# A change to a kernel

A Trainium2 kernel in Tile for eight cores. Each change is traced through the code before it is run; then its result is given, and at the end why.

## The inputs

From the reference program:

~~~python
kernel_name = 'mk_macaron_d1_jaxref_r4_a2a419'
~~~

The reference program's inputs, by name, type and shape, before any split over the cores:

~~~text
L0_attn_x: bfloat16 [4, 2048, 256]
L0_attn_Wq: bfloat16 [256, 256]
L0_attn_bq: bfloat16 [256]
L0_attn_Wk: bfloat16 [256, 256]
L0_attn_bk: bfloat16 [256]
L0_attn_Wv: bfloat16 [256, 256]
L0_attn_bv: bfloat16 [256]
L0_attn_Wo: bfloat16 [256, 256]
L0_attn_bo: bfloat16 [256]
L0_ffn_router_w: bfloat16 [256, 8]
L0_ffn_w1: bfloat16 [256, 1024]
L0_ffn_b1: bfloat16 [1024]
L0_ffn_w2: bfloat16 [1024, 256]
L0_ffn_b2: bfloat16 [256]
~~~

## The kernel

This version passes the check below.

~~~python
import numpy as np
import ml_dtypes
import concourse.bass as bass
import concourse.tile as tile
from concourse import mybir
from concourse.libnrt import PhysicalAddress, logical_to_physical_core_id
from concourse.kernels.custom_comms.operand import get_peer_info
ACT = mybir.ActivationFunctionType
ALU = mybir.AluOpType
AX = mybir.AxisListType
F32 = mybir.dt.float32
BF = mybir.dt.bfloat16
ET = mybir.EngineType
P = 128
D = 256
NH = 16
NT = 8
CT = 4
CW = CT * P
NF = 8
SCALE = 0.25
EPS = 1e-5
GC0 = 0.7978845608028654
GC1 = 0.044715
HOLD = 1.001
PE_COLS = 1800
SHIFT = 20.0
TINY = 1e-36
SUM_MIN = 1e-30
SUM_MAX = 1e33
def input_shard_spec():
    return {"L0_attn_x": (("core_a", "core_b"), "hbm", None)}
def _constants():
    half = 8
    inv = 1.0 / 10000.0 ** (np.arange(half, dtype=np.float32) / half)
    ang = np.outer(np.arange(2048, dtype=np.float32), inv)
    ang = np.concatenate([ang, ang], axis=-1)
    cs = np.concatenate([np.cos(ang), np.sin(ang)], axis=-1).astype(np.float32)
    table = np.zeros((8, 4, 32, 1024), np.float32)
    for r in range(8):
        own = cs[(r % 2) * 1024 : (r % 2 + 1) * 1024]
        own = own.reshape(P, NT, 32).transpose(2, 1, 0).reshape(32, 1024)
        table[r] = own
    ident = np.eye(P, dtype=np.float32).astype(ml_dtypes.bfloat16)
    fold = np.zeros((P, P), np.float32)
    for p in range(P):
        for m in range(P):
            if p // 32 == m // 32 and p % 16 == m % 16:
                fold[p, m] = 1.0
    fold = fold.astype(ml_dtypes.bfloat16)
    sel = np.zeros((P, 68), np.float32)
    for j in range(4):
        for d in range(16):
            sel[32 * j + d, 16 * j + d] = 1.0
        sel[32 * j + 16, 64 + j] = 1.0
    return table.reshape(1024, 1024), np.concatenate([ident, fold, sel.astype(ml_dtypes.bfloat16)], axis=1)
def _route(arm, dst_rank):
    rank = arm.logical % 8
    base = arm.logical - rank
    phys = logical_to_physical_core_id(base + dst_rank, arm.pa.node_id)
    info = get_peer_info(arm.pa, PhysicalAddress.from_phys(phys, node_id=arm.pa.node_id))
    return info.peer_pid, info.peer_routing_id, info.peer_dma_mask
def kernel(tc, ins, outs):
    nc = tc.nc
    table_np, mats_np = _constants()
    d_table = nc.inline_tensor(table_np, name="rope_table")
    d_mats = nc.inline_tensor(mats_np, name="mats_bf")
    pid = nc.sync.partition_id()
    x_in = ins["L0_attn_x"][0].rearrange("(p n) d -> p n d", n=NT)
    out_view = outs[0].rearrange("b (h p n) d -> (b h) p n d", h=2, n=NT)
    import contextlib
    with contextlib.ExitStack() as es:
        cp = es.enter_context(tc.sbuf_pool(name="const", bufs=1))
        wp = es.enter_context(tc.sbuf_pool(name="work", bufs=2))
        ptp = es.enter_context(tc.sbuf_pool(name="pt", bufs=6))
        ps_s = es.enter_context(tc.psum_pool(name="ps_s", bufs=3))
        ps_a = es.enter_context(tc.psum_pool(name="ps_a", bufs=1))
        ps_m = es.enter_context(tc.psum_pool(name="ps_m", bufs=1))
        def ctile(shape, dt, name):
            return cp.tile(shape, dt, name=name, tag=name)
        def pmisc(shape, dt, name):
            return ps_m.tile(shape, dt, name=name, tag="misc")
        def pacc(shape, dt, name):
            return ps_a.tile(shape, dt, name=name, tag="acc")
        def pbig(shape, dt, name):
            return ps_s.tile(shape, dt, name=name, tag="s")
        xp = [ctile([P, CT, D], BF, f"x{c}") for c in range(2)]
        wraw = {k: ctile([P, 2, D], BF, f"raw{k}") for k in ("Wk", "Wq", "Wv", "Wo")}
        mats = ctile([P, 2 * P + 68], BF, "mats")
        ident, fold, sel = mats[:, 0:P], mats[:, P : 2 * P], mats[:, 2 * P :]
        w1 = ctile([P, 2, 1024], BF, "w1")
        w2 = ctile([P, NF, D], BF, "w2")
        b1r = ctile([NF, P], BF, "b1r")
        blk = ctile([NF, NF, P], BF, "blk")
        rw = ctile([P, 2, 8], BF, "rw")
        rope = ctile([P, 1024], F32, "rope")
        rows = ctile([1, 5, D], BF, "rows")
        def wview(k):
            return ins[k].rearrange("(c p) f -> p c f", p=P)
        nc.sync.dma_start(out=xp[0][:, 0:2, :], in_=x_in[:, 0:2, :])
        nc.scalar.dma_start(out=xp[0][:, 2:4, :], in_=x_in[:, 2:4, :])
        nc.sync.dma_start(out=mats[:], in_=d_mats[:, :])
        nc.scalar.dma_start(out=wraw["Wk"][:], in_=wview("L0_attn_Wk"))
        nc.sync.dma_start(out=wraw["Wq"][:], in_=wview("L0_attn_Wq"))
        nc.scalar.dma_start(out=w1[:], in_=wview("L0_ffn_w1"))
        nc.sync.dma_start(out=b1r[:], in_=ins["L0_ffn_b1"][:].rearrange("(t p) -> t p", p=P))
        nc.sync.dma_start(out=rw[:], in_=wview("L0_ffn_router_w"))
        nc.sync.dma_start(out=wraw["Wv"][:], in_=wview("L0_attn_Wv"))
        nc.sync.dma_start(out=wraw["Wo"][:], in_=wview("L0_attn_Wo"))
        nc.sync.dma_start(out=xp[1][:], in_=x_in[:, CT:, :])
        nc.sync.dma_start(out=w2[:], in_=wview("L0_ffn_w2"))
        nc.sync.dma_start(out=rope[:], in_=d_table[bass.ds(pid * P, P), :])
        for i, k in enumerate(["L0_ffn_b2", "L0_attn_bq", "L0_attn_bk", "L0_attn_bv", "L0_attn_bo"]):
            nc.gpsimd.dma_start(out=rows[0:1, i, :], in_=ins[k][:].unsqueeze(0))
        warm = ctile([P, CW], BF, "warm")
        nc.vector.memset(warm[:], 0.0)
        ones = ctile([1, CW], BF, "ones")
        nc.vector.memset(ones[:], 1.0)
        nhalf = ctile([P, CT], F32, "nhalf")
        nc.gpsimd.memset(nhalf[:], -0.5)
        va = [ctile([P, CT, NH, 32], BF, f"va{c}") for c in range(4)]
        kT = [ctile([P, 4, CW], BF, f"kT{c}") for c in range(4)]
        qT = [ctile([P, 4, CW], BF, f"qT{c}") for c in range(2)]
        b1 = ctile([P, NF], F32, "b1")
        wT = {}
        bqk = {k: ctile([P, 4], F32, f"P{k}") for k in ("bq", "bk")}
        bvb = ctile([P, D], F32, "bvb")
        x1 = [ctile([P, CT, D], F32, f"x1_{c}") for c in range(2)]
        x2 = ctile([P, NT, D], F32, "x2")
        part = [ctile([P, CW], F32, f"part{g}") for g in range(4)]
        recs = ctile([P, 4, NT, 4], F32, "recs")
        lim = ctile([P, 4], F32, "lim")
        onec = ctile([P, 1], F32, "onec")
        nc.gpsimd.memset(onec[:], 1.0)
        okc = ctile([1, 1], F32, "okc")
        oks = ctile([1, 8, 1], F32, "oks")
        bad = ctile([1, 1], mybir.dt.int32, "bad")
        euler = ctile([P, 1, 8], F32, "euler")
        nc.gpsimd.memset(euler[:], float(np.e))
        def ln_pair_stats(src, a, b, mv, st, tag, stats=True):
            r = wp.tile([P, 2], F32, name=f"rs{tag}{a}", tag="rs", bufs=6)
            for t in range(a, b) if stats else ():
                nc.vector.bn_stats(st[:, t, :], src[:, t, :])
            for t in range(a, b):
                nc.vector.bn_aggr(mv[:, t, :], st[:, t, :])
            (nc.vector if b - a == 1 else nc.gpsimd).tensor_scalar(r[:, : b - a], mv[:, a:b, 1], EPS, None, op0=ALU.add)
            nc.gpsimd.tensor_tensor(r[:, : b - a], r[:, : b - a], nhalf[:, : b - a], op=ALU.pow)
            return r
        def ln_pair_norm(src, dst, a, b, mv, r):
            for t in range(a, b):
                nc.vector.tensor_scalar(dst[:, t, :], src[:, t, :], mv[:, t, 0:1], r[:, t - a : t - a + 1],
                                  op0=ALU.subtract, op1=ALU.mult)
        def safe_sums():
            flat = recs[:].rearrange("p g t j -> p (g t j)")
            nc.vector.tensor_reduce(lim[:, 0:1], flat, axis=AX.X, op=ALU.min)
            nc.vector.tensor_reduce(lim[:, 1:2], flat, axis=AX.X, op=ALU.max)
            nc.vector.tensor_scalar(lim[:, 2:3], lim[:, 0:1], 1.0 / SUM_MAX, None, op0=ALU.is_ge)
            nc.vector.scalar_tensor_tensor(lim[:, 3:4], lim[:, 1:2], 1.0 / SUM_MIN, lim[:, 2:3],
                                           op0=ALU.is_le, op1=ALU.mult)
        def ln_gen(src, dst, n, tag, before=None, between=None):
            st = wp.tile([P, CT, 6], F32, name=f"st{tag}", tag="st")
            mv = wp.tile([P, CT, 2], F32, name=f"mv{tag}", tag="mv")
            rs = []
            for a in range(0, n, 2):
                b = min(a + 2, n)
                if before is not None:
                    for t in range(a, b):
                        before(t)
                rs.append(ln_pair_stats(src, a, b, mv, st, tag))
                yield 99
            if between is not None:
                between()
            for i, a in enumerate(range(0, n, 2)):
                ln_pair_norm(src, dst, a, min(a + 2, n), mv, rs[i])
                yield 99
        def layernorm(*args, **kw):
            run(ln_gen(*args, **kw))
        work = [0]
        def mm(out, lhsT, rhs, **kw):
            work[0] += rhs.free_size() * rhs.partition_size() // P
            nc.tensor.matmul(out, lhsT=lhsT, rhs=rhs, **kw)
        def tr(out, src, idn):
            work[0] += P
            nc.tensor.transpose(out, src, idn)
        def transpose_gen(src, n, tag, out, pool=None, copy=None):
            w = n * P
            dst = wp.tile([P, 2, w], BF, name=f"tT{tag}", tag=f"tT{n}")
            ps = (pool or pmisc)([P, 2, w], BF, f"tp{tag}")
            for t in range(n):
                if t == 2:
                    yield HOLD
                for c in range(2):
                    tr(ps[:, c, t * P : (t + 1) * P], src[:, t, c * P : (c + 1) * P], ident)
            (copy or nc.vector.tensor_copy)(dst[:], ps[:])
            out.append(dst)
            yield 99
        def transposed(*args, **kw):
            out = []
            run(transpose_gen(*args, out, **kw))
            return out[0]
        def router_mm(xnT, n, tag, lp):
            for t in range(n):
                for c in range(2):
                    mm(lp[:, t, :], lhsT=xnT[:, c, t * P : (t + 1) * P], rhs=rw[:, c, :],
                       start=(c == 0), stop=(c == 1))
            top = wp.tile([P, CT, 8], F32, name=f"rt{tag}", tag="rt")
            d = wp.tile([P, CT, 2], F32, name=f"rd{tag}", tag="rd")
            for t in range(n):
                nc.vector.max(top[:, t, :], lp[:, t, :])
            nc.vector.tensor_tensor(d[:, :n], top[:, :n, 0:2], top[:, :n, 0:1].to_broadcast([P, n, 2]), op=ALU.subtract)
            nc.gpsimd.tensor_tensor(d[:, :n], euler[:, :, 0:2].to_broadcast([P, n, 2]), d[:, :n], op=ALU.pow)
            return d
        def router_w(d, n, tag):
            z = wp.tile([P, CT, 1], F32, name=f"rz{tag}", tag="rz")
            w = wp.tile([P, CT, 1], F32, name=f"rw{tag}", tag="rwt", bufs=4)
            nc.vector.tensor_tensor(z[:, :n], d[:, :n, 0:1], d[:, :n, 1:2], op=ALU.add)
            nc.vector.reciprocal(z[:, :n], z[:, :n])
            nc.vector.scalar_tensor_tensor(d[:, :n], d[:, :n], 0.5, z[:, :n].to_broadcast([P, n, 2]),
                                           op0=ALU.mult, op1=ALU.mult)
            nc.vector.tensor_tensor(w[:, :n], d[:, :n, 0:1], d[:, :n, 1:2], op=ALU.add)
            return w
        def router_last(xnT, lp):
            top = wp.tile([P, 8], F32, name="toplast", tag="toplast", bufs=1)
            d = wp.tile([P, 4], F32, name="dlast", tag="dlast", bufs=1)
            for c in range(2):
                mm(lp[:, 0, :], lhsT=xnT[:, c, :], rhs=rw[:, c, :], start=(c == 0), stop=(c == 1))
            nc.vector.max(top[:], lp[:, 0, :])
            nc.vector.tensor_scalar(d[:, 0:2], top[:, 0:2], top[:, 0:1], None, op0=ALU.subtract)
            nc.gpsimd.tensor_tensor(d[:, 0:2], euler[:, 0, 0:2], d[:, 0:2], op=ALU.pow)
            return d
        def router_last_w(d):
            nc.vector.tensor_scalar(d[:, 2:3], d[:, 0:1], d[:, 1:2], 2.0, op0=ALU.add, op1=ALU.mult)
            nc.vector.reciprocal(d[:, 2:3], d[:, 2:3])
            nc.vector.tensor_scalar(d[:, 3:4], d[:, 1:2], d[:, 2:3], None, op0=ALU.mult)
            w = wp.tile([P, CT, 1], F32, name="wlast", tag="rwt", bufs=4)
            nc.vector.scalar_tensor_tensor(w[:, 0, :], d[:, 0:1], d[:, 2:3], d[:, 3:4], op0=ALU.mult, op1=ALU.add)
            return w
        def ffn2_mm(ps, hT, t):
            mm(ps, lhsT=ones[:, :P], rhs=rows[0:1, 0, :], start=True, stop=False)
            for f in range(NF):
                mm(ps, lhsT=hT[:, f, t * P : (t + 1) * P], rhs=w2[:, f, :], start=False, stop=(f == NF - 1))
                if f % 2 == 1 and f < NF - 1:
                    yield HOLD
        def run(gen):
            for _ in gen:
                pass
        def hidden_direct(xnT, tag, after):
            hT = wp.tile([P, NF, CW], BF, name=f"hT{tag}", tag="hT4", bufs=2)
            for f in range(NF):
                ps = pbig([P, CW], F32, f"hp{tag}{f}")
                for c in range(2):
                    nc.tensor.matmul(ps[:], lhsT=w1[:, c, f * P : (f + 1) * P], rhs=xnT[:, c, :],
                                     start=(c == 0), stop=(c == 1))
                nc.scalar.activation(hT[:, f, :], ps[:], ACT.Gelu_apprx_tanh, bias=b1[:, f : f + 1])
                after(f)
            return hT
        def hidden_last(xnT, tag):
            hT = wp.tile([P, NF, P], BF, name=f"hT{tag}", tag="hT1", bufs=1)
            for a in range(2):
                ps = hidden_bias[a]
                for f in range(4):
                    for c in range(2):
                        mm(ps[:, f, :], lhsT=w1[:, c, (4 * a + f) * P : (4 * a + f + 1) * P], rhs=xnT[:, c, :],
                           start=False, stop=(c == 1 and f == 3))
                nc.scalar.activation(hT[:, 4 * a : 4 * a + 4, :], ps[:], ACT.Gelu_apprx_tanh)
            return hT
        hidden_bias = []
        tail_ps = []
        def prep_hidden_bias():
            for a in range(2):
                ps = pbig([P, 4, P], F32, f"hplast{a}")
                mm(ps[:], lhsT=b1r[:], rhs=blk[:, 4 * a : 4 * a + 4, :], start=True, stop=False)
                hidden_bias.append(ps)
        def hidden_tanh(xnT, n, tag, out):
            w = n * P
            hT = wp.tile([P, NF, w], BF, name=f"hT{tag}", tag=f"hT{n}", bufs=2 if n == 4 else 1)
            k = 512 // w
            s = 2 * k
            npair = NF // s
            if npair == 1:
                for f0 in (0, k):
                    ps = pmisc([P, k, w], F32, f"hp{tag}{f0}")
                    for b in range(k):
                        if b == k // 2:
                            yield HOLD
                        for c in range(2):
                            mm(ps[:, b, :], lhsT=w1[:, c, (f0 + b) * P : (f0 + b + 1) * P], rhs=xnT[:, c, :],
                               start=(c == 0), stop=(c == 1))
                    nc.vector.tensor_tensor(hT[:, f0 : f0 + k, :], ps[:],
                                            b1[:, f0 : f0 + k].unsqueeze(2).to_broadcast([P, k, w]), op=ALU.add)
                    yield 199
                v = wp.tile([P, s, w], BF, name=f"gv{tag}", tag="gv")
                nc.vector.tensor_tensor(v[:], hT[:], hT[:], op=ALU.mult)
                nc.vector.tensor_scalar(v[:], v[:], GC1, 1.0, op0=ALU.mult, op1=ALU.add)
                nc.vector.tensor_tensor(v[:], v[:], hT[:], op=ALU.mult)
                yield 199
                th = wp.tile([P, s, w], BF, name=f"gt{tag}", tag="gt")
                nc.scalar.activation(th[:], v[:], ACT.Tanh, scale=GC0)
                work[0] -= PE_COLS // 2
                yield 199
                nc.vector.tensor_scalar(th[:], th[:], 1.0, 0.5, op0=ALU.add, op1=ALU.mult)
                nc.vector.tensor_tensor(hT[:], th[:], hT[:], op=ALU.mult)
                yield 99
                out.append(hT)
                return
            for p in range(npair + 1):
                cur = hT[:, p * s : (p + 1) * s, :] if p < npair else None
                old = hT[:, (p - 1) * s : p * s, :] if p > 0 else None
                for a in range(2):
                    if cur is not None:
                        f0 = p * s + a * k
                        ps = pmisc([P, k, w], F32, f"hp{tag}{f0}")
                        mms = [(b, c) for b in range(k) for c in range(2)]
                        for i, (b, c) in enumerate(mms):
                            if i == len(mms) // 2:
                                yield HOLD
                            mm(ps[:, b, :], lhsT=w1[:, c, (f0 + b) * P : (f0 + b + 1) * P], rhs=xnT[:, c, :],
                                             start=(c == 0), stop=(c == 1))
                        nc.vector.tensor_tensor(hT[:, f0 : f0 + k, :], ps[:],
                                                b1[:, f0 : f0 + k].unsqueeze(2).to_broadcast([P, k, w]), op=ALU.add)
                    else:
                        yield 99
                    if old is not None and a == 0:
                        nc.vector.tensor_scalar(v[:], v[:], GC1, 1.0, op0=ALU.mult, op1=ALU.add)
                        nc.vector.tensor_tensor(v[:], v[:], old, op=ALU.mult)
                    if old is not None and a == 1:
                        th = wp.tile([P, s, w], BF, name=f"gt{tag}{p}", tag="gt")
                        nc.scalar.activation(th[:], v[:], ACT.Tanh, scale=GC0)
                        work[0] -= PE_COLS // 2
                    if cur is not None and a == 1:
                        v = wp.tile([P, s, w], BF, name=f"gv{tag}{p}", tag="gv")
                        nc.gpsimd.tensor_tensor(v[:], cur, cur, op=ALU.mult)
                    yield 199
                if old is not None:
                    nc.vector.tensor_scalar(th[:], th[:], 1.0, 0.5, op0=ALU.add, op1=ALU.mult)
                    nc.vector.tensor_tensor(old, th[:], old, op=ALU.mult)
                yield 99
            out.append(hT)
        def prep_weight(ps, k):
            for i in range(2):
                for o in range(2):
                    tr(ps[:, i, o * P : (o + 1) * P], wraw[k][:, o, i * P : (i + 1) * P], ident)
        def prep_qk(k):
            ps = pbig([P, 2, D], BF, f"wps{k}")
            prep_weight(ps, k)
            t = ctile([P, 2, NH, 32], BF, f"T{k}")
            v = ps[:].rearrange("p c (h d) -> p c h d", d=16)
            nc.scalar.copy(t[:, :, :, 0:16], v)
            nc.scalar.activation(t[:, :, :, 16:24], v[:, :, :, 8:16], ACT.Copy, scale=-1.0)
            nc.scalar.copy(t[:, :, :, 24:32], v[:, :, :, 0:8])
            wT[k] = t
        def prep_vo():
            ps = pbig([P, 2, 2, D], BF, "wpsvo")
            t = ctile([P, 2, 2, D], BF, "Tvo")
            for i, k in enumerate(("Wv", "Wo")):
                prep_weight(ps[:, i], k)
                wT[k] = t[:, i]
            nc.vector.tensor_copy(t[:], ps[:])
        def prep_bias_rows():
            for i, k in ((1, "bq"), (2, "bk")):
                t = ctile([1, NH, 32], BF, f"T{k}")
                v = rows[0:1, i, :].rearrange("p (h d) -> p h d", d=16)
                nc.gpsimd.tensor_copy(t[:, :, 0:16], v)
                nc.gpsimd.tensor_scalar(t[:, :, 16:24], v[:, :, 8:16], -1.0, None, op0=ALU.mult)
                nc.gpsimd.tensor_copy(t[:, :, 24:32], v[:, :, 0:8])
                wT[k] = t
        def prep_bias():
            ps = pacc([P, 8 + D], F32, "bps")
            for i, k in ((0, "bq"), (1, "bk")):
                for g in range(4):
                    mm(ps[:, 4 * i + g : 4 * i + g + 1], lhsT=wT[k][0:1, 4 * g : 4 * g + 4, :],
                                     rhs=ones[0:1, 0:1], start=True, stop=True)
            mm(ps[:, 8:], lhsT=ones[0:1, :P], rhs=rows[0:1, 3, :], start=True, stop=True)
            def evacuate():
                nc.vector.tensor_copy(bqk["bq"][:], ps[:, 0:4])
                nc.vector.tensor_copy(bqk["bk"][:], ps[:, 4:8])
                nc.vector.tensor_copy(bvb[:], ps[:, 8:])
            return evacuate
        def proj_mm(w, g, xnT, ps):
            for i in range(2):
                mm(ps[:], lhsT=wT[w][:, i, 4 * g : 4 * g + 4, :], rhs=xnT[:, i, :],
                                 start=(i == 0), stop=(i == 1))
                if i == 0:
                    yield HOLD
        def k_group(c, g, xnT, pool):
            ps = pool([P, CW], F32, f"pk{c}{g}")
            yield from proj_mm("Wk", g, xnT, ps)
            nc.vector.scalar_tensor_tensor(kT[c][:, g, :], ps[:], bqk["bk"][:, g : g + 1],
                                           rope[:, c * CW : (c + 1) * CW], op0=ALU.add, op1=ALU.mult)
            yield 199
        def q_group_a(c, g, xnT, pool, out):
            ps = pool([P, CW], F32, f"pq{c}{g}")
            yield from proj_mm("Wq", g, xnT, ps)
            r = wp.tile([P, CW], BF, name=f"rp{c}{g}", tag="rp")
            nc.vector.scalar_tensor_tensor(r[:], ps[:], bqk["bq"][:, g : g + 1],
                                           rope[:, c * CW : (c + 1) * CW], op0=ALU.add, op1=ALU.mult)
            out.append(r)
        def q_group_b(c, g, r, pool, copy):
            ps = pool([P, CW], F32, f"pf{c}{g}")
            mm(ps[:], lhsT=fold, rhs=r[:], start=True, stop=True)
            copy(qT[c][:, g, :], ps[:])
        def q_group(c, g, xnT, pool):
            out = []
            yield from q_group_a(c, g, xnT, pool, out)
            yield 199
            q_group_b(c, g, out[0], pool, nc.vector.tensor_copy)
            yield 199
        def v_proj(c, xnT, pools):
            for t0, pool in ((0, pools[0]), (2, pools[1])):
                ps = pool([P, 2, D], F32, f"pv{c}{t0}")
                for b in range(2):
                    if b == 1:
                        yield HOLD
                    t = t0 + b
                    for i in range(2):
                        mm(ps[:, b, :], lhsT=xnT[:, i, t * P : (t + 1) * P], rhs=wT["Wv"][:, i, :],
                                         start=(i == 0), stop=(i == 1))
                for b in range(2):
                    nc.vector.tensor_tensor(va[c][:, t0 + b, :, 0:16], ps[:, b, :].rearrange("p (h d) -> p h d", d=16),
                                            bvb[:].rearrange("p (h d) -> p h d", d=16), op=ALU.add)
                yield 199
        def exchange(c):
            with tc.collective(replica_groups=[list(range(8))], shared_outs=[kT[2 + c][:], va[2 + c][:]], sems=1,
                               alternate_barrier_sems=True) as cc:
                (recv,) = cc.sems
                for arm in tc.SwitchCoreId([ET.Pool], n=128):
                    peer_pid, rid, mask = _route(arm, (arm.logical % 8) ^ 1)
                    cc.remote_dma(kT[2 + c][:], kT[c][:], remote_sem=recv, pid=peer_pid, routing_id=rid, dma_engine_mask=mask)
                    cc.remote_dma(va[2 + c][:], va[c][:], remote_sem=recv, pid=peer_pid, routing_id=rid, dma_engine_mask=mask)
                    n = 2 * bin(mask).count("1")
                    cc.wait_inc(recv, n, acquire=[kT[2 + c][:], va[2 + c][:]])
        def share_flag():
            with tc.collective(replica_groups=[list(range(8))], shared_outs=[oks[:]], sems=1) as cc:
                (recv,) = cc.sems
                cc.remote_dma_broadcast_einops(oks[:], okc[:], remote_sem=recv, repeat="R p f -> S p R f")
                cc.wait_inc(recv, 16, acquire=[oks[:]])
        def gather(y, rbuf, t0, n, last=False, redo=False):
            q = nc.gpsimd if redo else nc.sync
            (nc.scalar if last else q).dma_start(out=out_view[0][:, t0 : t0 + n, :], in_=y[:])
            with tc.collective(replica_groups=[list(range(8))], shared_outs=[rbuf[:]], sems=1,
                               alternate_barrier_sems=True) as cc:
                (recv,) = cc.sems
                for arm in tc.SwitchCoreId([ET.Pool, ET.SP], n=128):
                    rank = arm.logical % 8
                    if rank == 0:
                        total = 0
                        for r in range(1, 8):
                            src = PhysicalAddress.from_phys(
                                logical_to_physical_core_id(arm.logical + r, arm.pa.node_id), node_id=arm.pa.node_id)
                            total += bin(get_peer_info(src, arm.pa).peer_dma_mask).count("1")
                        cc.wait_entry_barrier(synchronizes=[])
                        cc.wait_inc(recv, total, acquire=[rbuf[:]])
                        q.dma_start(out=out_view[1:8, :, t0 : t0 + n, :].rearrange("r p n d -> p r n d"), in_=rbuf[:])
                    else:
                        peer_pid, rid, mask = _route(arm, 0)
                        cc.remote_dma(rbuf[:, rank - 1], y[:], remote_sem=recv, pid=peer_pid, routing_id=rid,
                                      dma_engine_mask=mask)
        def mk_batches():
            out = []
            def seg(name, q0, n, kts, partial):
                m = 512 // n
                for g in range(4):
                    for i in range(0, len(kts), m):
                        out.append(dict(seg=name, q0=q0, n=n, g=g, kts=kts[i : i + m], first=i == 0,
                                        last=i + m >= len(kts), partial=partial))
            seg(0, 0, 512, list(range(0, 4)), 0)
            seg(1, 0, 512, list(range(8, 12)), 1)
            seg(2, 0, 512, list(range(4, 8)) + list(range(12, 16)), 2)
            seg(3, 512, 256, list(range(16)), None)
            seg(4, 768, 128, list(range(16)), None)
            seg(5, 896, 128, list(range(16)), None)
            for k, b in enumerate(out):
                b["id"] = k
            return out
        batches = mk_batches()
        acc_now = [None]
        def emit_qk(b, extra=0):
            n, g = b["n"], b["g"]
            tiles = [pbig([P, 2, CW], F32, f"s{b['id']}_{x}") for x in range(2)]
            for x in range(extra):
                nc.tensor.matmul(tiles[0][:, x % 2, :], lhsT=warm[:, :P], rhs=warm[:], start=True, stop=True)
            for m, kt in enumerate(b["kts"]):
                kc, kk = divmod(kt, CT)
                for j in range(4):
                    nc.tensor.matmul(tiles[j // 2][:, j % 2, m * n : (m + 1) * n],
                                     lhsT=kT[kc][32 * j : 32 * j + 32, g, kk * P : (kk + 1) * P],
                                     rhs=qT[b["q0"] // CW][32 * j : 32 * j + 32, g, b["q0"] % CW : b["q0"] % CW + n],
                                     start=True, stop=True, tile_position=(32 * j, 0))
            b["s"] = tiles
        def emit_exp(b):
            b["p"] = []
            for x in range(2):
                pt = ptp.tile([P, 2, CW], BF, name=f"p{b['id']}_{x}", tag="pt")
                nc.scalar.activation(pt[:], b["s"][x][:], ACT.Exp, scale=SCALE, bias=-SHIFT)
                b["p"].append(pt)
        def emit_pv(b):
            n, g = b["n"], b["g"]
            if b["first"]:
                acc_now[0] = ps_a.tile([P, CW], F32, name=f"acc{b['id']}", tag="acc")
            acc = acc_now[0]
            for m, kt in enumerate(b["kts"]):
                kc, kk = divmod(kt, CT)
                for j in range(4):
                    nc.tensor.matmul(acc[32 * j : 32 * j + 32, :n], lhsT=va[kc][:, kk, 4 * g + j, :],
                                     rhs=b["p"][j // 2][:, j % 2, m * n : (m + 1) * n],
                                     start=(b["first"] and m == 0), stop=(b["last"] and m == len(b["kts"]) - 1),
                                     tile_position=(0, 32 * j))
            if not b["last"]:
                return None
            with tc.high_priority():
                if b["partial"] == 0:
                    nc.vector.tensor_copy(part[g][:], acc[:])
                    return None
                if b["partial"] == 1:
                    nc.vector.tensor_tensor(part[g][:], acc[:], part[g][:], op=ALU.add)
                    return None
                fin = wp.tile([P, CW], BF, name=f"fin{b['id']}", tag="fin", bufs=4)
                if b["partial"] == 2:
                    nc.vector.scalar_tensor_tensor(fin[:], acc[:], TINY, part[g][:], op0=ALU.add, op1=ALU.add)
                else:
                    nc.vector.tensor_scalar(fin[:, :n], acc[:, :n], TINY, None, op0=ALU.add)
                return fin
        ctx_of = {}
        done_g = {}
        def norm_gen(fin, t0, n, g, name):
            if g == 0:
                ctx_of[t0] = wp.tile([P, n, D], BF, name=f"ctx{name}", tag=f"ctx{n}", bufs=1)
            ctx = ctx_of[t0]
            yield 99
            ps = pmisc([P, n, 68], F32, f"nz{name}{g}")
            for t in range(n):
                mm(ps[:, t, :], lhsT=fin[:, t * P : (t + 1) * P], rhs=sel, start=True, stop=True)
            rec = recs[:, g, t0 : t0 + n, :]
            nc.vector.reciprocal(rec, ps[:, :, 64:68])
            nc.vector.tensor_tensor(
                ctx[:, :, g * 64 : (g + 1) * 64].rearrange("p t (j d) -> p t j d", d=16),
                ps[:, :, 0:64].rearrange("p t (j d) -> p t j d", d=16),
                rec.unsqueeze(3).to_broadcast([P, n, 4, 16]), op=ALU.mult)
            done_g[t0] = done_g.get(t0, 0) + 1
        def warm_up(ps, n):
            for i in range(n):
                mm(ps[:], lhsT=warm[:, :P], rhs=warm[:], start=True, stop=True)
        def exact_head(t, g, j, dst):
            rows_j = slice(32 * j, 32 * j + 32)
            tag = f"e{t}{g}{j}"
            mx = wp.tile([P, 4], F32, name=f"mx{tag}", tag="mx")
            ss = []
            for x in range(2):
                s = pbig([P, 2, CW], F32, f"s{tag}{x}")
                for y in range(2):
                    mm(s[:, y, :], lhsT=qT[t // CT][rows_j, g, (t % CT) * P : (t % CT + 1) * P],
                                     rhs=kT[2 * x + y][rows_j, g, :], start=True, stop=True, tile_position=(32 * j, 0))
                nc.vector.tensor_reduce(mx[:, x : x + 1], s[:].rearrange("p a w -> p (a w)"), axis=AX.X, op=ALU.max)
                ss.append(s)
            nc.vector.tensor_tensor(mx[:, 2:3], mx[:, 0:1], mx[:, 1:2], op=ALU.max)
            nc.vector.tensor_scalar(mx[:, 3:4], mx[:, 2:3], -SCALE, None, op0=ALU.mult)
            acc = pacc([P, 32], F32, f"acc{tag}")
            for x in range(2):
                pt = ptp.tile([P, 2, CW], BF, name=f"p{tag}{x}", tag="pt")
                nc.scalar.activation(pt[:], ss[x][:], ACT.Exp, scale=SCALE, bias=mx[:, 3:4])
                tp = pmisc([P, 2, CW], BF, f"tp{tag}{x}")
                for kt in range(8):
                    c, kk = divmod(kt, CT)
                    tr(tp[:, c, kk * P : (kk + 1) * P], pt[:, c, kk * P : (kk + 1) * P], ident)
                pT = ptp.tile([P, 2, CW], BF, name=f"pT{tag}{x}", tag="pt")
                nc.vector.tensor_copy(pT[:], tp[:])
                for kt in range(8):
                    c, kk = divmod(kt, CT)
                    mm(acc[:], lhsT=pT[:, c, kk * P : (kk + 1) * P], rhs=va[2 * x + c][:, kk, 4 * g + j, :],
                                     start=(x == 0 and kt == 0), stop=(x == 1 and kt == 7))
            nc.vector.reciprocal(mx[:, 0:1], acc[:, 16:17])
            nc.vector.tensor_scalar(dst, acc[:, 0:16], mx[:, 0:1], None, op0=ALU.mult)
        def finish_gen(t0, n, last, rbuf, mark=""):
            tag = f"q{t0}{mark}"
            out = []
            yield from transpose_gen(ctx_of[t0], n, f"c{tag}", out)
            cT = out[0]
            if last:
                warm_up(tail_ps[0], 1)
            for a in range(0, n, 2):
                k = min(2, n - a)
                ps = pmisc([P, k, D], F32, f"po{tag}{a}")
                for b in range(k):
                    t = a + b
                    mm(ps[:, b, :], lhsT=ones[:, :P], rhs=rows[0:1, 4, :], start=True, stop=False)
                    for i in range(2):
                        mm(ps[:, b, :], lhsT=cT[:, i, t * P : (t + 1) * P], rhs=wT["Wo"][:, i, :],
                                         start=False, stop=(i == 1))
                    if b < k - 1:
                        yield HOLD
                T = t0 + a
                nc.vector.tensor_tensor(x2[:, T : T + k, :], ps[:], x1[T // CT][:, T % CT : T % CT + k, :], op=ALU.add)
                yield 99
            if last:
                prep_hidden_bias()
                warm_up(tail_ps[0], 6)
            src = x2[:, t0 : t0 + n, :]
            xn = wp.tile([P, n, D], BF, name=f"xn{tag}", tag=f"xn{n}", bufs=2 if n == 4 else 1)
            yield from ln_gen(src, xn, n, tag, between=safe_sums if last else None)
            yield 99
            if last:
                xnT = transposed(xn, n, tag)
                lp = pmisc([P, CT, 8], F32, f"lp{tag}")
                d = router_last(xnT, lp)
                hT = hidden_last(xnT, tag)
                w = router_last_w(d)
                cnt = pacc([1, 1], F32, "cnt")
                mm(cnt[:], lhsT=lim[:, 3:4], rhs=onec[:], start=True, stop=True)
                nc.scalar.copy(okc[:], cnt[:])
                share_flag()
            else:
                out = []
                yield from transpose_gen(xn, n, tag, out)
                xnT = out[0]
                lp = pmisc([P, CT, 8], F32, f"lp{tag}")
                d = router_mm(xnT, n, tag, lp)
                yield 99
                out = []
                yield from hidden_tanh(xnT, n, tag, out)
                hT = out[0]
                w = router_w(d, n, tag)
            y = wp.tile([P, n, D], BF, name=f"y{tag}", tag=f"yq{t0}", bufs=1)
            for t in range(n):
                ps = pmisc([P, D], F32, f"fp{tag}{t}")
                yield from ffn2_mm(ps[:], hT, t)
                nc.vector.scalar_tensor_tensor(y[:, t, :], ps[:], w[:, t, :], x2[:, t0 + t, :],
                                               op0=ALU.mult, op1=ALU.add)
                yield 99
            gather(y, rbuf, t0, n, last, bool(mark))
        def chunk1_gen(hT, wl):
            w = wl[0]
            pss = {}
            for t0 in range(0, CT, 2):
                ps = pmisc([P, 2, D], F32, f"fpB{t0}")
                for b in range(2):
                    yield from ffn2_mm(ps[:, b, :], hT, t0 + b)
                    if b == 0:
                        yield HOLD
                for b in range(2):
                    nc.vector.scalar_tensor_tensor(x1[1][:, t0 + b, :], ps[:, b, :], w[:, t0 + b, :], xp[1][:, t0 + b, :],
                                                   op0=ALU.mult, op1=ALU.add)
                yield 99
            xn = wp.tile([P, CT, D], BF, name="anB", tag="xn4", bufs=2)
            yield from ln_gen(x1[1], xn, CT, "aB")
            yield 99
            out = []
            yield from transpose_gen(xn, CT, "aB", out)
            an = out[0]
            for g in range(4):
                yield from k_group(1, g, an, pmisc)
            yield from v_proj(1, an, (pmisc, pmisc))
            exchange(1)
            for g in range(4):
                yield from q_group(1, g, an, pmisc)
        rbufs = {t0: ctile([P, 7, n, D], BF, f"rbuf{t0}") for t0, n in ((0, 4), (4, 2), (6, 1), (7, 1))}
        with tc.manual_schedule(engines={ET.PE, ET.Activation, ET.DVE, ET.Pool}):
            wps = pacc([P, CW], F32, "warmps")
            dummy = wp.tile([P, 1], F32, name="dummy", tag="dummy", bufs=1)
            nc.scalar.activation(dummy[:], warm[:, 0:1], ACT.Gelu_apprx_tanh)
            warm_up(wps, 8)
            def half_transpose(src, dst, ps, h, copy):
                for t in range(2 * h, 2 * h + 2):
                    for c in range(2):
                        nc.tensor.transpose(ps[:, c, (t % 2) * P : (t % 2 + 1) * P], src[:, t, c * P : (c + 1) * P], ident)
                copy(dst[:, :, h * 2 * P : (h + 1) * 2 * P], ps[:])
            xn = wp.tile([P, CT, D], BF, name="xnA", tag="xn4", bufs=2)
            st = wp.tile([P, CT, 6], F32, name="stA", tag="st")
            mv = wp.tile([P, CT, 2], F32, name="mvA", tag="mv")
            xnT = wp.tile([P, 2, CW], BF, name="tTA", tag="tT4")
            r0 = ln_pair_stats(xp[0], 0, 2, mv, st, "A")
            r1 = ln_pair_stats(xp[0], 2, 4, mv, st, "A")
            prep_qk("Wk")
            prep_qk("Wq")
            ln_pair_norm(xp[0], xn, 0, 2, mv, r0)
            ln_pair_norm(xp[0], xn, 2, 4, mv, r1)
            half_transpose(xn, xnT, pmisc([P, 2, 2 * P], BF, "tpA0"), 0, nc.vector.tensor_copy)
            warm_up(wps, 1)
            half_transpose(xn, xnT, pbig([P, 2, 2 * P], BF, "tpA1"), 1, nc.vector.tensor_copy)
            b1ps = pmisc([P, NF], BF, "b1ps")
            nc.tensor.transpose(b1ps[:], b1r[:], ident[:NF, :NF])
            nc.scalar.copy(b1[:], b1ps[:])
            prep_bias_rows()
            warm_up(wps, 1)
            prep_vo()
            pss = []
            def ffn2_f(hT, f, t):
                nc.tensor.matmul(pss[t], lhsT=hT[:, f, t * P : (t + 1) * P], rhs=w2[:, f, :],
                                 start=False, stop=(f == NF - 1))
            def bias2(t):
                nc.tensor.matmul(pss[t], lhsT=ones[:, :P], rhs=rows[0:1, 0, :], start=True, stop=False)
            keep = {}
            xnB = wp.tile([P, CT, D], BF, name="xnB", tag="xn4", bufs=2)
            def after(f):
                if f == 0:
                    lp = pmisc([P, CT, 8], F32, "lpA")
                    keep["d"] = router_mm(xnT, CT, "A", lp)
                    nc.gpsimd.tensor_copy(blk[:], ident[0:NF, 0:NF].unsqueeze(2).to_broadcast([NF, NF, P]))
                if f == 1:
                    keep["evac"] = prep_bias()
                if f == 3:
                    keep["evac"]()
                    stB = wp.tile([P, CT, 6], F32, name="stB", tag="st")
                    mvB = wp.tile([P, CT, 2], F32, name="mvB", tag="mv")
                    rB = [ln_pair_stats(xp[1], a, a + 2, mvB, stB, "B") for a in (0, 2)]
                    keep["w"] = router_w(keep["d"], CT, "A")
                    for a in (0, 2):
                        ln_pair_norm(xp[1], xnB, a, a + 2, mvB, rB[a // 2])
                    for c in range(2):
                        nc.gpsimd.memset(va[c][:, :, :, 16:32], 1.0)
            hA = hidden_direct(xnT, "A", after)
            w = keep["w"]
            pss.extend([pmisc([P, D], F32, "fpA0")[:], pacc([P, D], F32, "fpA1")[:]])
            bias2(0)
            bias2(1)
            for f in range(NF):
                ffn2_f(hA, f, 0)
                ffn2_f(hA, f, 1)
            xnTB = transposed(xnB, CT, "B", pool=pbig, copy=nc.scalar.copy)
            pair = [pbig([P, D], F32, f"fpA{t}") for t in (2, 3)]
            pss.extend([p[:] for p in pair])
            for t in (2, 3):
                bias2(t)
                for f in range(NF):
                    ffn2_f(hA, f, t)
            def residual(t):
                nc.vector.scalar_tensor_tensor(x1[0][:, t, :], pss[t], w[:, t, :], xp[0][:, t, :],
                                               op0=ALU.mult, op1=ALU.add)
            xn = wp.tile([P, CT, D], BF, name="anA", tag="anA", bufs=1)
            an = wp.tile([P, 2, CW], BF, name="anT", tag="anT", bufs=1)
            sta = wp.tile([P, CT, 6], F32, name="sta", tag="st")
            mva = wp.tile([P, CT, 2], F32, name="mva", tag="mv")
            ra = {}
            for t in (0, 1):
                residual(t)
            ra[0] = ln_pair_stats(x1[0], 0, 2, mva, sta, "a")
            residual(2)
            ra[2] = ln_pair_stats(x1[0], 2, 3, mva, sta, "a")
            ln_pair_norm(x1[0], xn, 0, 1, mva, ra[0])
            residual(3)
            nc.vector.bn_stats(sta[:, 3, :], x1[0][:, 3, :])
            ln_pair_norm(x1[0], xn, 1, 2, mva, ra[0][:, 1:2])
            ra[3] = ln_pair_stats(x1[0], 3, 4, mva, sta, "a", stats=False)
            ln_pair_norm(x1[0], xn, 2, 3, mva, ra[2])
            rq = []
            def after_b(f):
                if f == 2:
                    half_transpose(xn, an, pmisc([P, 2, 2 * P], BF, "tpa0"), 0, nc.vector.tensor_copy)
                    ln_pair_norm(x1[0], xn, 3, 4, mva, ra[3])
                if f == 5:
                    half_transpose(xn, an, pacc([P, 2, 2 * P], BF, "tpa1"), 1, nc.vector.tensor_copy)
                if f == 6:
                    run(q_group_a(0, 0, an, pmisc, rq))
                if f == 7:
                    run(k_group(0, 0, an, pbig))
            hB = hidden_direct(xnTB, "B", after_b)
            nc.scalar.activation(dummy[:], nhalf[:, 0:1], ACT.Exp)
            q_group_b(0, 0, rq[0], pacc, nc.vector.tensor_copy)
            emit_qk(batches[0])
            emit_exp(batches[0])
            run(v_proj(0, an, (pmisc, pacc)))
            def router_b_gen():
                lp = pmisc([P, CT, 8], F32, "lpB")
                d = router_mm(xnTB, CT, "B", lp)
                yield 99
                yield 99
                yield 99
                wB.append(router_w(d, CT, "B"))
                yield 99
            wB = []
            def start_gen():
                yield from k_group(0, 1, an, pmisc)
                yield from q_group(0, 1, an, pmisc)
                yield from k_group(0, 2, an, pmisc)
                yield from k_group(0, 3, an, pmisc)
                exchange(0)
                yield from q_group(0, 2, an, pmisc)
                yield from q_group(0, 3, an, pmisc)
            queue = [start_gen(), router_b_gen(), chunk1_gen(hB, wB)]
            safe = [True]
            debt = [0]
            def dummies():
                debt[0] = max(debt[0] + PE_COLS - 2 * CW - work[0], -CW // 2)
                work[0] = 0
                extra = min(max(round(debt[0] / CW), 0), 3)
                debt[0] -= extra * CW
                return extra
            skip = [0]
            def pump(budget):
                if skip[0]:
                    skip[0] -= 1
                    return
                while queue and budget > 0:
                    try:
                        cost = next(queue[0])
                        safe[0] = cost != HOLD
                        skip[0] = 1 if cost == 199 else 0
                        budget -= cost
                    except StopIteration:
                        safe[0] = True
                        queue.pop(0)
            def pump_norm():
                if norms and safe[0] and next(norms[0], None) is None:
                    norms.pop(0)
                    skip[0] = 0
                    return True
                return False
            seg_t = {2: (0, 4), 3: (4, 2), 4: (6, 1), 5: (7, 1)}
            norms = []
            for k, b in enumerate(batches):
                if k > 0:
                    emit_exp(b)
                if k + 1 < len(batches):
                    emit_qk(batches[k + 1], dummies())
                else:
                    tail_ps.append(pbig([P, CW], F32, "tailps"))
                    warm_up(tail_ps[0], 3)
                pump(2)
                fin = emit_pv(b)
                if fin is not None:
                    t0, n = seg_t[b["seg"]]
                    norms.append(norm_gen(fin, t0, n, b["g"], f"n{t0}"))
                    if b["g"] == 3:
                        def late(t0=t0, n=n, direct=(t0 == 7)):
                            while done_g.get(t0, 0) < 4:
                                yield 99
                            yield 99
                            yield from finish_gen(t0, n, direct, rbufs[t0])
                        queue.append(late())
                if not pump_norm():
                    pump(1)
            nc.scalar.activation(dummy[:], nhalf[:, 0:1], ACT.Gelu_apprx_tanh)
            while norms:
                pump_norm()
                if not safe[0]:
                    pump(1)
            warm_up(tail_ps[0], 2)
            while queue:
                pump(1000)
            nc.vector.tensor_reduce(lim[0:1, 0:1], oks[:].rearrange("p r f -> p (r f)"), axis=AX.X, op=ALU.min)
            nc.vector.tensor_scalar(bad[:], lim[0:1, 0:1], P - 0.5, None, op0=ALU.is_lt)
        unsafe = nc.values_load(bad[:], min_val=0, max_val=1)
        with tc.If(unsafe != 0, preferred_fallthrough_block=False):
            for t in range(NT):
                t0, n = next((a, b) for a, b in ((0, 4), (4, 2), (6, 1), (7, 1)) if a <= t < a + b)
                if t == t0:
                    ctx_of[t0] = wp.tile([P, n, D], BF, name=f"ctxr{t0}", tag=f"ctx{n}", bufs=1)
                for h in range(NH):
                    g, j = divmod(h, 4)
                    exact_head(t, g, j, ctx_of[t0][:, t - t0, h * 16 : h * 16 + 16])
                if t == t0 + n - 1:
                    run(finish_gen(t0, n, False, rbufs[t0], "r"))
~~~

## The check

Each version is built for the chip and then run in the instruction-level simulator with its race detector on. The run must end, and the outputs must be finite and agree with the reference within bounds. A version can fail by a data race, a semaphore race, a deadlock, NaN or inf, wrong values, a read of memory that it has not written, or a refusal by the build. The simulator fills memory that was never written with NaN and refuses most reads of bytes that still belong to an earlier tile. Tile gives a tile its slot at its first write; tiles of one tag take their slots in the order in which the code first writes them, while other ready work may be reordered; a deadlock over slots is found when the kernel is built.

## Change 1, to the kernel above

~~~diff
--- before.py
+++ after.py
@@ -590,7 +590,7 @@
                         yield HOLD
                 T = t0 + a
                 nc.vector.tensor_tensor(x2[:, T : T + k, :], ps[:], x1[T // CT][:, T % CT : T % CT + k, :], op=ALU.add)
-                yield 99
+                yield 199 if a + 2 < n else 99
             if last:
                 prep_hidden_bias()
                 warm_up(tail_ps[0], 6)
@@ -639,7 +639,7 @@
                 for b in range(2):
                     nc.vector.scalar_tensor_tensor(x1[1][:, t0 + b, :], ps[:, b, :], w[:, t0 + b, :], xp[1][:, t0 + b, :],
                                                    op0=ALU.mult, op1=ALU.add)
-                yield 99
+                yield 199 if t0 == 0 else 99
             xn = wp.tile([P, CT, D], BF, name="anB", tag="xn4", bufs=2)
             yield from ln_gen(x1[1], xn, CT, "aB")
             yield 99
@@ -799,13 +799,16 @@
                         safe[0] = True
                         queue.pop(0)
             def pump_norm():
-                if norms and safe[0] and next(norms[0], None) is None:
-                    norms.pop(0)
-                    skip[0] = 0
-                    return True
+                if norms and safe[0]:
+                    started[0] = next(norms[0], None) is not None
+                    if not started[0]:
+                        norms.pop(0)
+                        skip[0] = 0
+                        return True
                 return False
             seg_t = {2: (0, 4), 3: (4, 2), 4: (6, 1), 5: (7, 1)}
             norms = []
+            started = [False]
             for k, b in enumerate(batches):
                 if k > 0:
                     emit_exp(b)
@@ -814,7 +817,8 @@
                 else:
                     tail_ps.append(pbig([P, CW], F32, "tailps"))
                     warm_up(tail_ps[0], 3)
-                pump(2)
+                if not (norms and started[0] and safe[0]):
+                    pump(2)
                 fin = emit_pv(b)
                 if fin is not None:
                     t0, n = seg_t[b["seg"]]
~~~

### Trace

1. The diff in order.
 - `finish_gen`: the yield after the `x2` add becomes 199 when `a + 2 < n`. This can only happen for n=4, a=0.
 - `chunk1_gen`: the yield after the first residual pair becomes 199.
 - `pump_norm`: records in `started[0]` whether the head norm has yielded once.
 - `started = [False]`: a new Python list.
 - Main loop: `pump(2)` is skipped when a started norm is pending and `safe[0]` holds.
 No shape, semaphore or operand changes. Emission order changes, and it touches the pools with few slots: `misc` (1), `ctx1` (1), `fin` (4).

2. Costs. `pump(2)` takes two HOLDs, or a HOLD and a 99/199, or one 99/199. `pump(1)` takes one step. A 199 makes the next pump call return at once, unless a norm finishes first and sets `skip[0] = 0`. Below, A is the `pump(2)` call and B is the end of the same iteration. H is HOLD.

3. Does the 199 in `chunk1_gen` make K, V or Q late? `start_gen` ends at 9A and `router_b_gen` at 11A. The seven H of the first pair occupy 11A to 13A, where the 199 falls, and 13B is skipped. The second pair ends at 16A, layernorm at 18B, the transpose at 19A. The K groups finish at 20A, 21A, 22A and 23A, V at 24A and 25A, and `exchange(1)` comes at 26A. The Q groups finish at 27A, 29A, 31A and 33A. Batch 32 reads `kT[1]` and is emitted at k=31; batch 36 reads `kT[3]` at k=35; batch 64 reads `qT[1]` at k=63. Every write comes first in program order, so this closes.

4. Can a norm now take the single `misc` slot inside an open tile? `pump_norm` still requires `safe[0]`, and safe is False after every H. At the changed 199 yields, the DVE reads of `ps` have already been emitted. This closes on `if norms and safe[0]:`.

5. Is `started[0]` stale for a new norm? After a pop it is False, and a norm yields exactly once before finishing. If the pump is unsafe, `pump(2)` still runs, so no livelock arises. The flag itself is sound.

6. Which tiles relied on the skipped `pump(2)`? `norm_gen` does `ctx_of[t0] = wp.tile([P, n, D], BF, ..., tag=f"ctx{n}", bufs=1)`. For t0=6 and t0=7, n is 1, so both use tag `ctx1` with one slot. The ctx of t0=7 is first written in the second half of its g=0 norm. By then, are the transposes in `finish_gen(6)` that read the old ctx already emitted? The queue must be followed by hand.

7. Queue for t0=0. At k=63 the g=3 norm starts and 63B gives late 99. At 64, A is skipped and the norm finishes.
 - 65A late 99, 65B H, 66A 99, 66B H, 67A 199 (new), 67B skipped, 68A H,99. Layernorm and its trailing yield run 68B to 70B; 71A transpose; 71B router, with the seg 3 g=0 norm started. 72 is norm only.
 - `hidden_tanh` (npair=4): 73A, 74A, 75A end p=0. 75B, 76A, 77A, 78A end p=1. 78B, 79A give half of p=2; 80 is norm only; 81A, 82A end p=2. 82B, 83A, 84A, 85A end p=3. For p=4: 85B 99, 86A 199, 87A 99, 87B 199, 88 norm only, 89A 99.
 - FFN tiles: 89B to 90B, 91A to 92A, 92B to 93B, 94A to 95A. At 95B `gather` is emitted and late(4) yields 99 with three groups done.

8. Queue for t0=4 (n=2). 96 is norm only. 97A late 99, 97B transpose, 98A H,99, 98B stats, 99A normalise, 99B the extra 99 (seg 4 g=0 norm started). 100 is norm only and writes the ctx of t0=6.
 - 101A transpose, 101B router. Hidden, npair=2: 102A H,199; 103A H,199, g=1 norm starts, 103B uses up the skip; 104 norm only; 105A 99. 105B H, 106A 199, 107A H,199, g=2 norm starts; 108 norm only; 109A 99. Then 109B 99, 110A 199, 111A 99, g=3 norm starts, late(6) is appended, 111B 199. 112 norm only, so `done_g[6]` is 4. 113A 99.
 - FFN: 113B H, 114A H,H, 114B 99; 115A H,H, 115B H, 116A 99.

9. The seg 5 g=0 norm. Its fin arrives at k=115, where safe is False, so it does not start. At k=116 A runs (`started[0]` is False) and ends on 99, so safe is True. `pump_norm` starts the norm. 116B: `finish_gen(4)` ends with `gather`; late(6) finds `done_g[6]` at 4 and takes its unconditional `yield 99`. No transpose of the ctx of t0=6 has been emitted.
 At k=117 the new test `norms and started[0] and safe[0]` is true, so A is skipped. `pump_norm` then emits the second half: the `nz` matmul, the reciprocal, and the `tensor_tensor` that first writes the t0=7 ctx. `transpose_gen(ctx_of[6], ...)` is emitted only at 118A.

10. Does the old schedule escape? Without the skip, the queue reaches late(6) sooner: 114A takes its first 99 with three groups done, the g=3 norm finishes in 114, 115A takes the second 99, and 115B emits the transposes of the t0=6 ctx. The seg 5 norm writes in 116. That order is legal by one step, which confirms that the count resolves against the passing code.

11. Can reordering rescue the new order? The t0=7 ctx write needs the `ctx1` slot, so it waits for the release of the t0=6 ctx, and so for its transposes. Those transposes write `tp`, a `misc` tile first written after the `nz` tile in code order. `misc` has one slot, so `tp` waits for the release of `nz`, which is read by that very `tensor_tensor`. The cycle is ctx7 write → transpose of ctx6 → `misc` slot → ctx7 write. It does not depend on timing, and `tc.manual_schedule` over PE and DVE suggests even less freedom.

12. Remaining places. `fin` holds four tiles and at most two norms are pending up to this point. `recs` slices are distinct per t0. The fallback branch creates its own ctx tiles after the main body. None fails earlier.

13. Weighing. The new yields are harmless. The skipped `pump(2)` puts the second `ctx1` tile's first write ahead of the first tile's only PE reads, with one slot in both `ctx1` and `misc`. The slot cycle is certain on every schedule and should be found at build time as a deadlock.

Verdict before the run: it deadlocks (chance of passing: 4 in 100).

### Result

The version deadlocked.

~~~text
concourse.bass_interp.DeadlockException: Deadlock detected!
Tile ctxn7_4591 (needed by I-4797, InstTensorTensor from kernel.py::535) is waiting for a slot of tag 'ctx1' of pool 'work' (bufs=1); all of that tag's slots are held by ctxn6_3811.
Tile tpcq6_4822 (needed by I-4823, InstMatmult from kernel.py::184) is waiting for a slot of tag 'misc' of pool 'ps_m' (bufs=1); all of that tag's slots are held by nzn70_4794.
If the tiles on a line above must be live at the same time, raise bufs= for their tag or give some of them another tag.
Core 0, ins I-4824, InstMatmult from kernel.py::184 deadlocked waiting for instruction I-4823, InstMatmult from kernel.py::184 to start in instruction I-4824
Core 0, ins I-4825, InstTensorCopy from kernel.py::194 deadlocked waiting for instruction I-4824, InstMatmult from kernel.py::184 to complete in instruction I-4825
Core 0, ins I-4825, InstTensorCopy from kernel.py::194 deadlocked waiting for instruction I-4823, InstMatmult from kernel.py::184 to complete in instruction I-4825
Core 0, ins I-4825, InstTensorCopy from kernel.py::194 deadlocked waiting for instruction I-4797, InstTensorTensor from kernel.py::535 to start in instruction I-4825
Core 0, ins I-4826, InstMatmult from kernel.py::504 deadlocked waiting for instruction I-4824, InstMatmult from kernel.py::184 to start in instruction I-4826
Core 0, ins I-4827, InstMatmult from kernel.py::504 deadlocked waiting for instruction I-4826, InstMatmult from kernel.py::504 to start in instruction I-4827
Core 0, ins I-4828, InstMatmult from kernel.py::504 deadlocked waiting for instruction I-4826, InstMatmult from kernel.py::504 to start in instruction I-4828
Core 0, ins I-4829, InstMatmult from kernel.py::504 deadlocked waiting for instruction I-4828, InstMatmult f
~~~

## Trying a fix

Steps 9 and 11 found this fault: `ctxn7_4591` is the t0=7 context, `ctxn6_3811` the t0=6 one, and `tpcq6_4822` the transpose tile waiting behind `nzn70_4794`. A second `ctx1` slot breaks the cycle; the fallback allocates that tag too, so both calls change.

~~~diff
--- before.py
+++ after.py
@@ -525,5 +525,5 @@
         def norm_gen(fin, t0, n, g, name):
             if g == 0:
-                ctx_of[t0] = wp.tile([P, n, D], BF, name=f"ctx{name}", tag=f"ctx{n}", bufs=1)
+                ctx_of[t0] = wp.tile([P, n, D], BF, name=f"ctx{name}", tag=f"ctx{n}", bufs=2 if n == 1 else 1)
             ctx = ctx_of[t0]
             yield 99
@@ -848,5 +848,5 @@
                 t0, n = next((a, b) for a, b in ((0, 4), (4, 2), (6, 1), (7, 1)) if a <= t < a + b)
                 if t == t0:
-                    ctx_of[t0] = wp.tile([P, n, D], BF, name=f"ctxr{t0}", tag=f"ctx{n}", bufs=1)
+                    ctx_of[t0] = wp.tile([P, n, D], BF, name=f"ctxr{t0}", tag=f"ctx{n}", bufs=2 if n == 1 else 1)
                 for h in range(NH):
                     g, j = divmod(h, 4)
~~~

The t0=7 write takes the free slot, `nz` is released, and the t0=6 transposes follow at 118A. Only t0=6 and t0=7 use `ctx1` in the main body. The extra slot is 512 bytes per partition; a rough total near 203 KiB leaves room below about 208 KiB. The later norms start only on safe yields, and `finish_gen(6)` still precedes `finish_gen(7)`. A hidden later ordering fault is the remaining risk, and it looks small. Chance of passing: 90 in 100.

The patched version passed the check.

The run confirms that a second `ctx1` slot removes the deadlock with the new yields and the skipped `pump(2)` kept. The patch cures the fault for the check and adds no order; it gives up 512 bytes per partition, and the patched version was not run on a chip. The fallback hunk is not proven on its own. Another place to mend is the guard before `pump(2)`, which could spare that one norm.

## Why change 1 failed

The rule is Tile's: tiles of one tag get their slots in the order of their first writes, and a slot frees only after the old tile's last use. With one slot, the last read of the old context has to be able to run without the new context's first write. Before the change, the unskipped `pump(2)` kept `finish_gen(6)` ahead of that write; no dependency in the code enforced it.

On a chip. The build stops while the instructions are being ordered, so no program exists and nothing reaches a chip.

The trace in hindsight. The forecast of a deadlock was right. Steps 9 and 11 decided it and hold. Step 10 names the emission order that protected the passing code.

The result bears out step 11: reordering did not rescue the order. The patched version keeps the new yields and the skipped pump, and it passes, which supports steps 3 to 5 and the reading that the new order failed for want of a second `ctx1` slot.

To carry over. When a change to a hand-written interleaving delays one generator against another, follow tiles that share a one-slot tag across both: emit the last read of the old tile before the first write of the new one, or make sure that the read can run without that write. Here it could not, because it needed the slot of a second one-slot tag, which that write's instruction still held.
